# A change to a kernel

A Trainium2 kernel in Tile for eight cores. Each change is traced through the code before it is run; then its result is given, and at the end why.

## The inputs

From the reference program:

~~~python
kernel_name = 'mk_adaln_d1_jaxref_r8_c6b569'
~~~

The reference program's inputs, by name, type and shape, before any split over the cores:

~~~text
L0_attn_x: bfloat16 [16, 256, 256]
L0_attn_Wq: bfloat16 [256, 256]
L0_attn_bq: bfloat16 [256]
L0_attn_Wk: bfloat16 [256, 256]
L0_attn_bk: bfloat16 [256]
L0_attn_Wv: bfloat16 [256, 256]
L0_attn_bv: bfloat16 [256]
L0_attn_Wo: bfloat16 [256, 256]
L0_attn_bo: bfloat16 [256]
L0_attn_spiral_weight: bfloat16 [16]
L0_attn_helix_rotation: bfloat16 [256]
L0_ffn_gate_w: bfloat16 [256, 32]
L0_ffn_wg: bfloat16 [32, 256, 96]
L0_ffn_wu: bfloat16 [32, 256, 96]
L0_ffn_wd: bfloat16 [32, 96, 256]
L0_ffn_sg: bfloat16 [256, 192]
L0_ffn_su: bfloat16 [256, 192]
L0_ffn_sd: bfloat16 [192, 256]
L0_c: bfloat16 [16, 256]
L0_wmod: bfloat16 [256, 1536]
~~~

## The kernel

This version passes the check below.

~~~python
import numpy as np
import concourse.bass as bass
import concourse.tile as tile
from concourse import mybir
from concourse.kernels.custom_comms.mesh import tile_mesh_allgather_device
F32 = mybir.dt.float32
F16 = mybir.dt.float16
BF = mybir.dt.bfloat16
AF = mybir.ActivationFunctionType
ALU = mybir.AluOpType
AX = mybir.AxisListType
ET = mybir.EngineType
NB = 24
def input_shard_spec():
    return {
        "L0_attn_x": (("core_a", "core_b", "hbm"), None, None),
        "L0_c": (("core_a", "core_b", "hbm"), None),
    }
def _const16():
    ident = np.eye(128, dtype=np.float16)
    sel = np.zeros((128, 2, 128), np.float16)
    for e in range(2):
        for i in range(4):
            sel[32 * i + e, e, :] = 1
    ones = np.ones((128, 128), np.float16)
    mask = np.zeros((128, 2), np.float16)
    for e in range(2):
        mask[:, e] = (np.arange(128) // 16) % 2 == e
    return np.concatenate([ident, sel.reshape(128, 256), ones, mask], axis=1)
def kernel(tc, ins, outs):
    nc = tc.nc
    out = outs[0]
    g = {k.replace("L0_attn_", "").replace("L0_ffn_", "").replace("L0_", ""): v for k, v in ins.items()}
    c16_d = nc.inline_tensor(_const16(), name="c16")
    with (
        tc.sbuf_pool(name="sb", bufs=1) as P,
        tc.sbuf_pool(name="wk", bufs=2) as W,
        tc.psum_pool(name="ps", bufs=1) as PS,
        tc.manual_schedule(engines={ET.PE, ET.Activation, ET.DVE, ET.Pool, ET.SP}),
    ):
        xs = P.tile([128, 4, 256], BF, name="xs")
        cT = P.tile([128, 2, 2], BF, name="cT")
        wmod = P.tile([128, 2, 1536], BF, name="wmod")
        c16 = P.tile([128, 514], F16, name="c16")
        vec = P.tile([128, 6, 2], BF, name="vec")
        wnat = P.tile([128, 4, 2, 256], BF, name="wnat")
        wg = P.tile([128, 2, 32, 96], BF, name="wg")
        wu = P.tile([128, 2, 32, 96], BF, name="wu")
        wd = P.tile([128, 24, 256], BF, name="wd")
        gw = P.tile([128, 2, 32], BF, name="gw")
        sg = P.tile([128, 2, 192], BF, name="sg")
        su = P.tile([128, 2, 192], BF, name="su")
        sd = P.tile([96, 2, 256], BF, name="sd")
        x2d = g["x"].rearrange("b s d -> (b s) d").rearrange("(k p) d -> p k d", p=128)
        wm = g["wmod"].rearrange("(p j) n -> p j n", j=2)
        def wload(n, k):
            nc.sync.dma_start(out=wnat[:, n], in_=g[k].rearrange("(j p) d -> p j d", p=128))
        def vload(eng, n, k):
            eng.dma_start(out=vec[:, n], in_=g[k].rearrange("(j p) -> p j", p=128))
        nc.sync.dma_start(out=xs[:, 0:2], in_=x2d[:, 0:2])
        nc.scalar.dma_start(out=cT[:], in_=g["c"].rearrange("b (p j) -> p b j", j=2))
        nc.gpsimd.dma_start(out=c16[:], in_=c16_d[:])
        nc.scalar.dma_start(out=wmod[:, :, 0:512], in_=wm[:, :, 0:512])
        vload(nc.sync, 0, "helix_rotation")
        wload(0, "Wq")
        sp = g["spiral_weight"]
        for j in range(2):
            nc.gpsimd.dma_start(
                out=vec[:, 5, j:j + 1],
                in_=sp[8 * j:8 * j + 8].unsqueeze(1).to_broadcast([8, 16]),
            )
        wload(1, "Wk")
        vload(nc.sync, 1, "bq")
        vload(nc.sync, 2, "bk")
        wload(2, "Wv")
        nc.sync.dma_start(out=xs[:, 2:4], in_=x2d[:, 2:4])
        vload(nc.sync, 3, "bv")
        vload(nc.sync, 4, "bo")
        nc.sync.dma_start(out=wmod[:, :, 512:1536], in_=wm[:, :, 512:1536])
        wload(3, "Wo")
        for j in range(2):
            nc.sync.dma_start(out=wg[:, j], in_=g["wg"][:, 128 * j:128 * j + 128].rearrange("e p f -> p e f"))
            nc.sync.dma_start(out=wu[:, j], in_=g["wu"][:, 128 * j:128 * j + 128].rearrange("e p f -> p e f"))
        nc.sync.dma_start(out=gw[:], in_=g["gate_w"].rearrange("(j p) n -> p j n", p=128))
        nc.sync.dma_start(out=sg[:], in_=g["sg"].rearrange("(j p) n -> p j n", p=128))
        nc.sync.dma_start(out=su[:], in_=g["su"].rearrange("(j p) n -> p j n", p=128))
        nc.sync.dma_start(out=sd[:], in_=g["sd"].rearrange("(p j) n -> p j n", j=2))
        nc.sync.dma_start(out=wd[:], in_=g["wd"].rearrange("e f d -> (e f) d").rearrange("(p c) d -> p c d", c=24))
        ident = c16[:, 0:128]
        sel = c16[:, 128:384].rearrange("p (e k) -> p e k", e=2)
        ones = c16[:, 384:512]
        mask = c16[:, 512:514]
        nhalf = P.tile([128, 2], F32, name="nhalf")
        warm = P.tile([128, 2], F32, name="warm")
        csF = P.tile([128, 2, 2], F32, name="csF")
        csT = P.tile([128, 2, 2, 2], F16, name="csT")
        y = P.tile([128, 2], F32, name="y")
        yr = P.tile([128, 2], F32, name="yr")
        f = P.tile([128, 2], F32, name="f")
        fE = P.tile([128, 2, 2], F32, name="fE")
        fb = P.tile([128, 2, 2], F32, name="fb")
        b32 = P.tile([128, 4, 2], F32, name="b32")
        mod = P.tile([128, 6, 2, 2], F32, name="mod")
        mlo = P.tile([128, 6, 2, 2], F32, name="mlo")
        WT = P.tile([128, 3, 2, 256], BF, name="WT")
        gaWo = P.tile([128, 2, 2, 256], F16, name="gaWo")
        dgb = P.tile([128, 2, 3, 2, 128], F16, name="dgb")
        gbb = P.tile([128, 2, 256], F32, name="gbb")
        gabo = P.tile([128, 2, 2], F32, name="gabo")
        hT = P.tile([128, 2, 512], F16, name="hT")
        qT = P.tile([128, 2, 2, 2, 256], F16, name="qT")
        kT = P.tile([128, 2, 2, 256], F16, name="kT")
        Va = P.tile([128, 4, 16, 17], F16, name="Va")
        mn = P.tile([128, 2, 2, 2, 128], BF, name="mn")
        aT = P.tile([128, 2, 2, 256], F16, name="aT")
        x2 = P.tile([128, 4, 256], F32, name="x2")
        h2T = P.tile([128, 2, 512], F16, name="h2T")
        C = P.tile([128, 512], BF, name="C")
        ao = P.tile([128, 2, 2, 2, 8, 16], F16, name="ao")
        acB = P.tile([128, 13, 2, 256], BF, name="acB")
        yb = P.tile([128, 4, 256], BF, name="yb")
        allb = P.tile([128, 2, 8, 512], BF, name="allb")
        def pair(nm, *shape, dt=F32):
            t = PS.tile([128, 2048 // mybir.dt.size(dt)], dt, name=nm, tag="p", bufs=8)
            n = int(np.prod(shape))
            names = "abcd"[:len(shape)]
            return t[:, 0:n].rearrange("p (%s) -> p %s" % (" ".join(names), " ".join(names)), **dict(zip(names, shape)))
        nc.vector.memset(warm[:], 0.0)
        nc.gpsimd.memset(nhalf[:], -0.5)
        nc.vector.memset(mn[:], 0.0)
        nc.vector.memset(Va[:, :, :, 16:17], 1.0)
        nc.scalar.activation(warm[:], warm[:], AF.Silu)
        def ln1_stats(b):
            mv = W.tile([128, 2, 2], F32, name="mv1")
            for q in range(2):
                st = W.tile([128, 6], F32, name="st1")
                nc.vector.bn_stats(st[:], xs[:, 2 * b + q])
                nc.vector.bn_aggr(mv[:, q], st[:])
            ve = W.tile([128, 2], F32, name="ve1")
            rs = W.tile([128, 2], F32, name="rs1")
            nc.vector.tensor_scalar(ve[:], mv[:, :, 1], 1e-5, None, ALU.add)
            nc.gpsimd.tensor_tensor(rs[:], ve[:], nhalf[:], ALU.pow)
            return mv, rs
        def ln1_norm(b, mv, rs, eng):
            xh = W.tile([128, 2, 256], F16, name="xh")
            for q in range(2):
                eng.tensor_scalar(xh[:, q], xs[:, 2 * b + q], mv[:, q, 0:1], rs[:, q:q + 1], ALU.subtract, ALU.mult)
            return xh
        def ln1_T(b, xh, dve=False):
            hp = pair("hp", 2, 256, dt=F16)
            for j in range(2):
                for q in range(2):
                    nc.tensor.transpose(hp[:, j, 128 * q:128 * q + 128], xh[:, q, 128 * j:128 * j + 128], ident)
            for j in range(2):
                hb = hT[:, j, 256 * b:256 * b + 256]
                if dve and j == 1:
                    nc.vector.tensor_scalar(hb, hp[:, j], mod[:, 1, j, b:b + 1], mod[:, 0, j, b:b + 1], ALU.mult, ALU.add)
                else:
                    nc.scalar.activation(hb, hp[:, j], AF.Identity, bias=mod[:, 0, j, b:b + 1], scale=mod[:, 1, j, b:b + 1])
        def wT(n, copy):
            wp = pair("wp", 2, 256)
            for jd in range(2):
                for jo in range(2):
                    nc.tensor.matmul(wp[:, jd, 128 * jo:128 * jo + 128], lhsT=wnat[:, n, jo, 128 * jd:128 * jd + 128], rhs=ident, start=True, stop=True)
            copy(WT[:, n], wp)
        def proj(b, T, dve=False):
            hb = hT[:, :, 256 * b:256 * b + 256]
            qk = [pair("qk", 256) for n in range(2)]
            for n in range(2):
                for j in range(2):
                    nc.tensor.matmul(qk[n], lhsT=WT[:, n, j, 128 * T:128 * T + 128], rhs=hb[:, j], start=(j == 0), stop=(j == 1))
            nc.scalar.activation(qT[:, b, T, 0], qk[0], AF.Identity, bias=fb[:, 0, T:T + 1], scale=fE[:, 0, T:T + 1])
            if dve:
                nc.vector.tensor_scalar(qT[:, b, T, 1], qk[0], fE[:, 1, T:T + 1], fb[:, 1, T:T + 1], ALU.mult, ALU.add)
                nc.vector.tensor_scalar(kT[:, b, T], qk[1], b32[:, 1, T:T + 1], None, ALU.add)
            else:
                nc.scalar.activation(qT[:, b, T, 1], qk[0], AF.Identity, bias=fb[:, 1, T:T + 1], scale=fE[:, 1, T:T + 1])
                nc.scalar.activation(kT[:, b, T], qk[1], AF.Identity, bias=b32[:, 1, T:T + 1])
        def proj_v(b):
            vp = pair("vp", 2, 256)
            for k in range(2):
                for j in range(2):
                    nc.tensor.matmul(vp[:, k], lhsT=hT[:, j, 256 * b + 128 * k:256 * b + 128 * k + 128], rhs=WT[:, 2, j], start=(j == 0), stop=(j == 1))
            nc.scalar.copy(Va[:, 2 * b:2 * b + 2, :, 0:16], vp.rearrange("p k (h d) -> p k h d", h=16))
        def S(u, q):
            b, T = u // 2, u % 2
            s = [pair("s", 2, 256) for _ in range(4)]
            for e in range(2):
                for i in range(4):
                    nc.tensor.matmul(s[i][:, e], lhsT=qT[32 * i:32 * i + 32, b, T, e, 128 * q:128 * q + 128], rhs=kT[32 * i:32 * i + 32, b, T], start=True, stop=True)
            mq = mn[:, b, T, q].rearrange("p (i r) -> p i r", r=32)
            for h in range(4):
                nc.vector.tensor_reduce(mq[:, h, 0:2], s[h], axis=AX.X, op=ALU.max, negate=True)
        def M(u):
            b, T = u // 2, u % 2
            mtp = pair("mtp", 256)
            for q in range(2):
                nc.tensor.matmul(mtp[:, 128 * q:128 * q + 128], lhsT=mn[:, b, T, q], rhs=ident, start=True, stop=True)
            mT = W.tile([128, 256], BF, name="mT")
            nc.scalar.copy(mT[:], mtp)
            pT = W.tile([128, 2, 4, 2, 256], F16, name="pT")
            mps[u] = mT, pT
        mps = {}
        def St(u, kb):
            b, T = u // 2, u % 2
            mT, pT = mps[u]
            t = [pair("t", 2, 256) for _ in range(4)]
            for e in range(2):
                for i in range(4):
                    nc.tensor.matmul(t[i][:, e], lhsT=kT[32 * i:32 * i + 32, b, T, 128 * kb:128 * kb + 128], rhs=qT[32 * i:32 * i + 32, b, T, e], start=True, stop=False)
                for i in range(4):
                    nc.tensor.matmul(t[i][:, e], lhsT=sel[32 * i:32 * i + 32, e], rhs=mT[32 * i:32 * i + 32], start=False, stop=True)
            for h in range(4):
                nc.scalar.activation(pT[:, kb, h], t[h], AF.Exp)
        def AV(u):
            b, T = u // 2, u % 2
            pT = mps[u][1]
            av = pair("av", 2, 8, 17)
            for q in range(2):
                for i in range(4):
                    for e in range(2):
                        n = 2 * i + e
                        for kb in range(2):
                            nc.tensor.matmul(av[:, q, n], lhsT=pT[:, kb, i, e, 128 * q:128 * q + 128], rhs=Va[:, 2 * b + kb, 8 * T + n], start=(kb == 0), stop=(kb == 1))
            return av
        def norm(u, av):
            b, T = u // 2, u % 2
            rec = W.tile([128, 2, 8], F32, name="rec")
            nc.vector.reciprocal(rec[:], av[:, :, :, 16])
            nc.vector.tensor_tensor(ao[:, b, T], av[:, :, :, 0:16], rec[:].unsqueeze(3).to_broadcast([128, 2, 8, 16]), ALU.mult)
        def aoT(u):
            b, T = u // 2, u % 2
            ap = pair("ap", 256, dt=F16)
            for q in range(2):
                nc.tensor.transpose(ap[:, 128 * q:128 * q + 128], ao[:, b, T, q].rearrange("p h d -> p (h d)"), ident)
            nc.scalar.activation(aT[:, b, T], ap, AF.Identity, bias=b32[:, 2, T:T + 1])
        def outproj(b):
            xp = pair("xp", 2, 256)
            for q in range(2):
                nc.tensor.matmul(xp[:, q], lhsT=ident, rhs=xs[:, 2 * b + q], start=True, stop=False, skip_group_check=True)
                for jb in range(2):
                    nc.tensor.matmul(xp[:, q, 128 * jb:128 * jb + 128], lhsT=ones, rhs=dgb[:, b, 1, jb], start=False, stop=False, skip_group_check=True)
                for j in range(2):
                    nc.tensor.matmul(xp[:, q], lhsT=aT[:, b, j, 128 * q:128 * q + 128], rhs=gaWo[:, b, j], start=False, stop=(j == 1), skip_group_check=True)
            nc.scalar.copy(x2[:, 2 * b:2 * b + 2], xp)
        def ln2(b):
            mv = W.tile([128, 2, 2], F32, name="mv2")
            for q in range(2):
                st = W.tile([128, 6], F32, name="st2")
                nc.vector.bn_stats(st[:], x2[:, 2 * b + q])
                nc.vector.bn_aggr(mv[:, q], st[:])
            ve = W.tile([128, 2], F32, name="ve2")
            rs = W.tile([128, 2], F32, name="rs2")
            nc.vector.tensor_scalar(ve[:], mv[:, :, 1], 1e-5, None, ALU.add)
            nc.gpsimd.tensor_tensor(rs[:], ve[:], nhalf[:], ALU.pow)
            return mv, rs
        def ln2_norm(b, mv, rs):
            xh = W.tile([128, 2, 256], F16, name="xh2")
            for q in range(2):
                nc.vector.tensor_scalar(xh[:, q], x2[:, 2 * b + q], mv[:, q, 0:1], rs[:, q:q + 1], ALU.subtract, ALU.mult)
            return xh
        def h2(b, xh):
            hp = pair("hp2", 2, 256, dt=F16)
            for j in range(2):
                for q in range(2):
                    nc.tensor.transpose(hp[:, j, 128 * q:128 * q + 128], xh[:, q, 128 * j:128 * j + 128], ident)
            for j in range(2):
                nc.scalar.activation(h2T[:, j, 256 * b:256 * b + 256], hp[:, j], AF.Identity, bias=mod[:, 3, j, b:b + 1], scale=mod[:, 4, j, b:b + 1])
        def logits(b):
            lp = pair("lp", 64)
            for q in range(2):
                for j in range(2):
                    nc.tensor.matmul(lp[:, 32 * q:32 * q + 32], lhsT=h2T[:, j, 256 * b + 128 * q:256 * b + 128 * q + 128], rhs=gw[:, j], start=(j == 0), stop=(j == 1))
            sc = W.tile([128, 2, 32], F32, name="sc")
            nc.scalar.activation(sc[:].rearrange("p q e -> p (q e)"), lp, AF.Exp, scale=-1.0)
            return sc
        def route(b, sc):
            nc.vector.tensor_scalar(sc[:], sc[:], 1.0, None, ALU.add)
            nc.vector.reciprocal(sc[:], sc[:])
            top = W.tile([128, 2, 8], F32, name="top")
            wt = W.tile([128, 2, 32], F32, name="wt")
            den = W.tile([128, 2], F32, name="den")
            wx = W.tile([128, 2, 32, 4], F16, name="wx")
            for q in range(2):
                nc.vector.max(top[:, q], sc[:, q])
            for q in range(2):
                nc.vector.scalar_tensor_tensor(wt[:, q], sc[:, q], top[:, q, 5:6], sc[:, q], ALU.is_ge, ALU.mult, accum_out=den[:, q:q + 1])
            nc.vector.tensor_scalar(den[:], den[:], 1e-20, None, ALU.add)
            nc.vector.reciprocal(den[:], den[:])
            for q in range(2):
                nc.vector.tensor_scalar(wx[:, q], wt[:, q].unsqueeze(2).to_broadcast([128, 32, 4]), den[:, q:q + 1], None, ALU.mult)
            return wx
        def ctr(b, wx):
            cp = pair("cp", 256, dt=F16)
            for q in range(2):
                nc.tensor.transpose(cp[:, 128 * q:128 * q + 128], wx[:, q].rearrange("p e r -> p (e r)"), ident)
            nc.scalar.copy(C[:, 256 * b:256 * b + 256], cp)
        def gated(m):
            sgn = W.tile([128, 2, 2], F32, name="sgn")
            nc.vector.tensor_scalar(sgn[:], mod[:, m], 0.0, 2.0, ALU.is_ge, ALU.mult)
            nc.vector.scalar_tensor_tensor(mod[:, m], mod[:, m], -1.0, mod[:, m], ALU.mult, ALU.max)
            nc.vector.tensor_scalar(mod[:, m], mod[:, m], 0.25, None, ALU.max)
            nc.vector.scalar_tensor_tensor(mod[:, m], sgn[:], -1.0, mod[:, m], ALU.add, ALU.mult)
        def modcols(m0, m1):
            mp = pair("mp", 6, 2, 4)
            for m in range(m0, m1):
                for jb in range(2):
                    for j in range(2):
                        cols = wmod[:, j, 256 * m + 128 * jb:256 * m + 128 * jb + 128]
                        nc.tensor.matmul(mp[:, m, jb], lhsT=cols, rhs=csT[:, j].rearrange("p h b -> p (h b)"), start=(j == 0), stop=(j == 1))
            nc.vector.tensor_copy(mlo[:, m0:m1], mp[:, m0:m1, :, 2:4])
            nc.vector.tensor_tensor(mod[:, m0:m1], mp[:, m0:m1, :, 0:2], mlo[:, m0:m1], ALU.add)
        def diag(b, n, col):
            for jb in range(2):
                nc.gpsimd.tensor_scalar(dgb[:, b, n, jb], ident, col[:, jb, b:b + 1], None, ALU.mult)
        def gawo(b):
            wp = pair("wp", 2, 256)
            for jd in range(2):
                for jo in range(2):
                    nc.tensor.matmul(wp[:, jd, 128 * jo:128 * jo + 128], lhsT=wnat[:, 3, jo, 128 * jd:128 * jd + 128], rhs=dgb[:, b, 0, jo], start=True, stop=True)
            nc.scalar.copy(gaWo[:, b], wp)
        MAGIC = 1.5 * 2.0 ** 23
        mvA, rsA = ln1_stats(0)
        nc.scalar.activation(csF[:], cT[:].rearrange("p b j -> p j b"), AF.Silu)
        nc.vector.tensor_copy(csT[:, :, 0], csF[:])
        nc.vector.tensor_tensor(csT[:, :, 1], csF[:], csT[:, :, 0], ALU.subtract)
        nc.vector.tensor_scalar(y[:], vec[:, 0], 1.0 / np.pi, None, ALU.mult)
        nc.vector.tensor_scalar(yr[:], y[:], MAGIC, -MAGIC, ALU.add, ALU.add)
        nc.vector.tensor_tensor(y[:], y[:], yr[:], ALU.subtract)
        nc.vector.tensor_scalar(y[:], y[:], 0.4999999, -0.4999999, ALU.min, ALU.max)
        nc.scalar.activation(f[:], y[:], AF.Sin, scale=float(2 * np.pi))
        nc.scalar.activation(warm[:], f[:], AF.Exp)
        xhA = ln1_norm(0, mvA, rsA, nc.vector)
        wT(0, nc.vector.tensor_copy)
        modcols(0, 2)
        nc.vector.tensor_scalar(mod[:, 1], mod[:, 1], 1.0, None, ALU.add)
        ln1_T(0, xhA, True)
        wT(1, nc.scalar.copy)
        nc.vector.scalar_tensor_tensor(f[:], f[:], 0.125, vec[:, 5], ALU.mult, ALU.mult)
        nc.vector.tensor_copy(b32[:, 0:2], vec[:, 1:3])
        nc.vector.tensor_tensor(fE[:], f[:].unsqueeze(1).to_broadcast([128, 2, 2]), mask.unsqueeze(2).to_broadcast([128, 2, 2]), ALU.mult)
        nc.vector.tensor_tensor(fb[:], fE[:], b32[:, 0].unsqueeze(1).to_broadcast([128, 2, 2]), ALU.mult)
        proj(0, 0, True)
        proj(0, 1)
        S(0, 0)
        mvB, rsB = ln1_stats(1)
        xhB = ln1_norm(1, mvB, rsB, nc.vector)
        S(0, 1)
        ln1_T(1, xhB)
        wT(2, nc.scalar.copy)
        proj(1, 0)
        S(1, 0)
        proj(1, 1)
        proj_v(0)
        proj_v(1)
        modcols(2, 6)
        M(0)
        gated(2)
        nc.vector.tensor_copy(b32[:, 2:4], vec[:, 3:5])
        for b in range(2):
            nc.vector.tensor_tensor(gabo[:, :, b], mod[:, 2, :, b], b32[:, 3], ALU.mult)
        for b in range(2):
            diag(b, 0, mod[:, 2])
            diag(b, 1, gabo[:])
        gated(5)
        nc.vector.tensor_scalar(mod[:, 4], mod[:, 4], 1.0, None, ALU.add)
        diag(0, 2, mod[:, 5])
        diag(1, 2, mod[:, 5])
        St(0, 0)
        S(1, 1)
        St(0, 1)
        S(2, 0)
        M(1)
        gawo(0)
        St(1, 0)
        norm(0, AV(0))
        S(2, 1)
        St(1, 1)
        aoT(0)
        S(3, 0)
        M(2)
        gawo(1)
        St(2, 0)
        norm(1, AV(1))
        S(3, 1)
        St(2, 1)
        aoT(1)
        outproj(0)
        M(3)
        lA = ln2(0)
        xh2A = ln2_norm(0, *lA)
        St(3, 0)
        norm(2, AV(2))
        h2(0, xh2A)
        St(3, 1)
        aoT(2)
        scA = logits(0)
        wxA = route(0, scA)
        gp = pair("gp", 2, 256)
        for b in range(2):
            for jb in range(2):
                nc.tensor.matmul(gp[:, b, 128 * jb:128 * jb + 128], lhsT=ones, rhs=dgb[:, b, 2, jb], start=True, stop=True)
        nc.scalar.copy(gbb[:], gp)
        norm(3, AV(3))
        ctr(0, wxA)
        def block(b, n, fast=False):
            M_ = 96 if n == 0 else 128
            gu = [pair("gu", 2, 256) for _ in range(2)]
            for z, src, sh in ((0, wg, sg), (1, wu, su)):
                for k in range(2):
                    for j in range(2):
                        if n == 0:
                            lw = sh[:, j, k:192:2]
                        else:
                            lw = src[:, j].rearrange("p e f -> p (e f)")[:, 2 * n - 2 + k:3072:24]
                        nc.tensor.matmul(gu[z][0:M_, k], lhsT=lw, rhs=h2T[:, j, 256 * b:256 * b + 256], start=(j == 0), stop=(j == 1))
            si = W.tile([128, 2, 256], BF, name="si", bufs=3)
            ac = acB[:, n] if b == 1 else W.tile([128, 2, 256], BF, name="ac", bufs=4)[:]
            nc.scalar.activation(si[0:M_], gu[0][0:M_], AF.Silu)
            if n == 0:
                nc.vector.tensor_tensor(ac[0:M_], si[0:M_], gu[1][0:M_], ALU.mult)
            else:
                sj = W.tile([128, 2, 256], BF, name="sj", bufs=3)
                nc.vector.tensor_tensor(sj[:], si[:], gu[1], ALU.mult)
                eng = nc.vector if fast else nc.gpsimd
                eng.tensor_tensor(ac, sj[:], C[:, 256 * b:256 * b + 256].unsqueeze(1).to_broadcast([128, 2, 256]), ALU.mult)
            return ac, M_, n
        def down(ya, blk, qs):
            ac, M_, n = blk
            for k in range(2):
                rhs = sd[:, k] if n == 0 else wd[:, 2 * n - 2 + k]
                for q in qs:
                    nc.tensor.matmul(ya[:, q], lhsT=ac[0:M_, k, 128 * q:128 * q + 128], rhs=rhs, start=(n == 0 and k == 0 and q == 0), stop=(n == 12 and k == 1), skip_group_check=True)
        def final(b, q, ya, eng):
            tb = 2 * b + q
            tmp = W.tile([128, 256], F32, name="tmp")
            nc.vector.tensor_tensor(tmp[:], ya[:, q], gbb[:, b], ALU.mult)
            eng.tensor_tensor(yb[:, tb], tmp[:], x2[:, tb], ALU.add)
        def send(b):
            tile_mesh_allgather_device(tc, allb[:, b], yb[:, 2 * b:2 * b + 2].rearrange("p k d -> p (k d)"), "R p f -> S p R f", replica_groups=[list(range(8))])
            for r in range(8):
                nc.sync.dma_start(out=out[2 * r + b].rearrange("(k p) d -> p k d", p=128), in_=allb[:, b, r].rearrange("p (k d) -> p k d", k=2))
        ya = [pair("ya", 2, 256) for _ in range(2)]
        blks = []
        for n in range(13):
            blks.append(block(0, n))
            if n >= 2:
                down(ya[0], blks[n - 2], (0, 1))
            if n == 0:
                aoT(3)
            if n == 1:
                outproj(1)
                lB = ln2(1)
                xh2B = ln2_norm(1, *lB)
            if n == 3:
                h2(1, xh2B)
            if n == 4:
                scB = logits(1)
                wxB = route(1, scB)
            if n == 6:
                ctr(1, wxB)
        blkB = []
        for n in range(13):
            blkB.append(block(1, n, fast=n > 11))
            if n < 2:
                down(ya[0], blks[11 + n], (0, 1))
            else:
                down(ya[1], blkB[n - 2], (0,))
            if n == 2:
                for q in range(2):
                    final(0, q, ya[0], nc.gpsimd)
        for n in range(11, 13):
            down(ya[1], blkB[n], (0,))
        for n in range(13):
            down(ya[1], blkB[n], (1,))
        for q in range(2):
            final(1, q, ya[1], nc.vector)
        send(0)
        send(1)
~~~

## The check

Each version is built for the chip and then run in the instruction-level simulator with its race detector on. The run must end, and the outputs must be finite and agree with the reference within bounds. A version can fail by a data race, a semaphore race, a deadlock, NaN or inf, wrong values, a read of memory that it has not written, or a refusal by the build. The simulator fills memory that was never written with NaN and refuses most reads of bytes that still belong to an earlier tile. Tile gives a tile its slot at its first write; tiles of one tag take their slots in the order in which the code first writes them, while other ready work may be reordered; a deadlock over slots is found when the kernel is built. The race detector takes semaphore waits and drains, with what follows from them, as order. Queue order serves between TensorE's matmuls and transposes, except in the row-tile case below; on another engine it does not order a compute instruction's write after an earlier compute instruction's read, whatever the distance. It also counts as data races, when nothing orders them, two engines on one PSUM bank and 32-partition quadrant, reads included; two matmuls from different row tiles of one tiling mode into one bank and quadrant; and two Pool instructions in which different Q7 cores both read or both write the same 16 partitions, the cores being counted from each operand's start partition. A wait on an engine's compute instruction covers its earlier compute instructions. Most reads of SBUF or PSUM bytes last written under another tensor's name are refused, padding included.

## Change 1, to the kernel above

~~~diff
--- before.py
+++ after.py
@@ -127,6 +127,8 @@
             return t[:, 0:n].rearrange("p (%s) -> p %s" % (" ".join(names), " ".join(names)), **dict(zip(names, shape)))
         nc.vector.memset(warm[:], 0.0)
         nc.gpsimd.memset(nhalf[:], -0.5)
+        ebase = P.tile([128, 64], F32, name="ebase")
+        nc.gpsimd.memset(ebase[:], float(np.e))
         nc.vector.memset(mn[:], 0.0)
         nc.vector.memset(Va[:, :, :, 16:17], 1.0)
         nc.scalar.activation(warm[:], warm[:], AF.Silu)
@@ -165,14 +167,14 @@
             copy(WT[:, n], wp)
         def proj(b, T, dve=False):
             hb = hT[:, :, 256 * b:256 * b + 256]
-            qk = [pair("qk", 256) for n in range(2)]
-            for n in range(2):
+            qk = [pair("qk", 256) for n in range(3 if dve else 2)]
+            for t, n in zip(qk, (0, 0, 1) if dve else (0, 1)):
                 for j in range(2):
-                    nc.tensor.matmul(qk[n], lhsT=WT[:, n, j, 128 * T:128 * T + 128], rhs=hb[:, j], start=(j == 0), stop=(j == 1))
+                    nc.tensor.matmul(t, lhsT=WT[:, n, j, 128 * T:128 * T + 128], rhs=hb[:, j], start=(j == 0), stop=(j == 1))
             nc.scalar.activation(qT[:, b, T, 0], qk[0], AF.Identity, bias=fb[:, 0, T:T + 1], scale=fE[:, 0, T:T + 1])
             if dve:
-                nc.vector.tensor_scalar(qT[:, b, T, 1], qk[0], fE[:, 1, T:T + 1], fb[:, 1, T:T + 1], ALU.mult, ALU.add)
-                nc.vector.tensor_scalar(kT[:, b, T], qk[1], b32[:, 1, T:T + 1], None, ALU.add)
+                nc.vector.tensor_scalar(qT[:, b, T, 1], qk[1], fE[:, 1, T:T + 1], fb[:, 1, T:T + 1], ALU.mult, ALU.add)
+                nc.vector.tensor_scalar(kT[:, b, T], qk[2], b32[:, 1, T:T + 1], None, ALU.add)
             else:
                 nc.scalar.activation(qT[:, b, T, 1], qk[0], AF.Identity, bias=fb[:, 1, T:T + 1], scale=fE[:, 1, T:T + 1])
                 nc.scalar.activation(kT[:, b, T], qk[1], AF.Identity, bias=b32[:, 1, T:T + 1])
@@ -191,13 +193,13 @@
             mq = mn[:, b, T, q].rearrange("p (i r) -> p i r", r=32)
             for h in range(4):
                 nc.vector.tensor_reduce(mq[:, h, 0:2], s[h], axis=AX.X, op=ALU.max, negate=True)
-        def M(u):
+        def M(u, copy=nc.scalar.copy):
             b, T = u // 2, u % 2
             mtp = pair("mtp", 256)
             for q in range(2):
                 nc.tensor.matmul(mtp[:, 128 * q:128 * q + 128], lhsT=mn[:, b, T, q], rhs=ident, start=True, stop=True)
             mT = W.tile([128, 256], BF, name="mT")
-            nc.scalar.copy(mT[:], mtp)
+            copy(mT[:], mtp)
             pT = W.tile([128, 2, 4, 2, 256], F16, name="pT")
             mps[u] = mT, pT
         mps = {}
@@ -228,12 +230,15 @@
             rec = W.tile([128, 2, 8], F32, name="rec")
             nc.vector.reciprocal(rec[:], av[:, :, :, 16])
             nc.vector.tensor_tensor(ao[:, b, T], av[:, :, :, 0:16], rec[:].unsqueeze(3).to_broadcast([128, 2, 8, 16]), ALU.mult)
-        def aoT(u):
+        def aoT(u, dve=False):
             b, T = u // 2, u % 2
             ap = pair("ap", 256, dt=F16)
             for q in range(2):
                 nc.tensor.transpose(ap[:, 128 * q:128 * q + 128], ao[:, b, T, q].rearrange("p h d -> p (h d)"), ident)
-            nc.scalar.activation(aT[:, b, T], ap, AF.Identity, bias=b32[:, 2, T:T + 1])
+            if dve:
+                nc.vector.tensor_scalar(aT[:, b, T], ap, b32[:, 2, T:T + 1], None, ALU.add)
+            else:
+                nc.scalar.activation(aT[:, b, T], ap, AF.Identity, bias=b32[:, 2, T:T + 1])
         def outproj(b):
             xp = pair("xp", 2, 256)
             for q in range(2):
@@ -242,7 +247,7 @@
                     nc.tensor.matmul(xp[:, q, 128 * jb:128 * jb + 128], lhsT=ones, rhs=dgb[:, b, 1, jb], start=False, stop=False, skip_group_check=True)
                 for j in range(2):
                     nc.tensor.matmul(xp[:, q], lhsT=aT[:, b, j, 128 * q:128 * q + 128], rhs=gaWo[:, b, j], start=False, stop=(j == 1), skip_group_check=True)
-            nc.scalar.copy(x2[:, 2 * b:2 * b + 2], xp)
+            nc.vector.tensor_copy(x2[:, 2 * b:2 * b + 2], xp)
         def ln2(b):
             mv = W.tile([128, 2, 2], F32, name="mv2")
             for q in range(2):
@@ -271,12 +276,16 @@
             for q in range(2):
                 for j in range(2):
                     nc.tensor.matmul(lp[:, 32 * q:32 * q + 32], lhsT=h2T[:, j, 256 * b + 128 * q:256 * b + 128 * q + 128], rhs=gw[:, j], start=(j == 0), stop=(j == 1))
-            sc = W.tile([128, 2, 32], F32, name="sc")
-            nc.scalar.activation(sc[:].rearrange("p q e -> p (q e)"), lp, AF.Exp, scale=-1.0)
-            return sc
+            sc = W.tile([128, 64], F32, name="sc")
+            if b == 0:
+                nc.scalar.activation(sc[:], lp, AF.Exp, scale=-1.0)
+            else:
+                nc.vector.tensor_scalar(sc[:], lp, -1.0, None, ALU.mult)
+                nc.gpsimd.tensor_tensor(sc[:], ebase[:], sc[:], ALU.pow)
+            return sc[:].rearrange("p (q e) -> p q e", q=2)
         def route(b, sc):
-            nc.vector.tensor_scalar(sc[:], sc[:], 1.0, None, ALU.add)
-            nc.vector.reciprocal(sc[:], sc[:])
+            nc.vector.tensor_scalar(sc, sc, 1.0, None, ALU.add)
+            nc.vector.reciprocal(sc, sc)
             top = W.tile([128, 2, 8], F32, name="top")
             wt = W.tile([128, 2, 32], F32, name="wt")
             den = W.tile([128, 2], F32, name="den")
@@ -297,19 +306,25 @@
             nc.scalar.copy(C[:, 256 * b:256 * b + 256], cp)
         def gated(m):
             sgn = W.tile([128, 2, 2], F32, name="sgn")
-            nc.vector.tensor_scalar(sgn[:], mod[:, m], 0.0, 2.0, ALU.is_ge, ALU.mult)
-            nc.vector.scalar_tensor_tensor(mod[:, m], mod[:, m], -1.0, mod[:, m], ALU.mult, ALU.max)
-            nc.vector.tensor_scalar(mod[:, m], mod[:, m], 0.25, None, ALU.max)
-            nc.vector.scalar_tensor_tensor(mod[:, m], sgn[:], -1.0, mod[:, m], ALU.add, ALU.mult)
-        def modcols(m0, m1):
+            nc.gpsimd.tensor_scalar(sgn[:], mod[:, m], 0.0, 2.0, ALU.is_ge, ALU.mult)
+            nc.gpsimd.tensor_scalar(sgn[:], sgn[:], -1.0, None, ALU.add)
+            nc.gpsimd.tensor_tensor(mod[:, m], sgn[:], mod[:, m], ALU.mult)
+            nc.gpsimd.tensor_scalar(mod[:, m], mod[:, m], 0.25, None, ALU.max)
+            nc.gpsimd.tensor_tensor(mod[:, m], sgn[:], mod[:, m], ALU.mult)
+        def modcols(m0, m1, eng):
             mp = pair("mp", 6, 2, 4)
             for m in range(m0, m1):
                 for jb in range(2):
                     for j in range(2):
                         cols = wmod[:, j, 256 * m + 128 * jb:256 * m + 128 * jb + 128]
                         nc.tensor.matmul(mp[:, m, jb], lhsT=cols, rhs=csT[:, j].rearrange("p h b -> p (h b)"), start=(j == 0), stop=(j == 1))
-            nc.vector.tensor_copy(mlo[:, m0:m1], mp[:, m0:m1, :, 2:4])
-            nc.vector.tensor_tensor(mod[:, m0:m1], mp[:, m0:m1, :, 0:2], mlo[:, m0:m1], ALU.add)
+            if eng is nc.vector:
+                nc.vector.tensor_copy(mlo[:, m0:m1], mp[:, m0:m1, :, 2:4])
+                nc.vector.tensor_tensor(mod[:, m0:m1], mp[:, m0:m1, :, 0:2], mlo[:, m0:m1], ALU.add)
+            else:
+                mS = P.tile([128, 6, 2, 4], F32, name="mS")
+                nc.scalar.copy(mS[:, m0:m1], mp[:, m0:m1])
+                nc.gpsimd.tensor_tensor(mod[:, m0:m1], mS[:, m0:m1, :, 0:2], mS[:, m0:m1, :, 2:4], ALU.add)
         def diag(b, n, col):
             for jb in range(2):
                 nc.gpsimd.tensor_scalar(dgb[:, b, n, jb], ident, col[:, jb, b:b + 1], None, ALU.mult)
@@ -332,68 +347,68 @@
         nc.scalar.activation(warm[:], f[:], AF.Exp)
         xhA = ln1_norm(0, mvA, rsA, nc.vector)
         wT(0, nc.vector.tensor_copy)
-        modcols(0, 2)
+        modcols(0, 2, nc.vector)
         nc.vector.tensor_scalar(mod[:, 1], mod[:, 1], 1.0, None, ALU.add)
-        ln1_T(0, xhA, True)
-        wT(1, nc.scalar.copy)
         nc.vector.scalar_tensor_tensor(f[:], f[:], 0.125, vec[:, 5], ALU.mult, ALU.mult)
         nc.vector.tensor_copy(b32[:, 0:2], vec[:, 1:3])
         nc.vector.tensor_tensor(fE[:], f[:].unsqueeze(1).to_broadcast([128, 2, 2]), mask.unsqueeze(2).to_broadcast([128, 2, 2]), ALU.mult)
         nc.vector.tensor_tensor(fb[:], fE[:], b32[:, 0].unsqueeze(1).to_broadcast([128, 2, 2]), ALU.mult)
+        ln1_T(0, xhA, True)
+        wT(1, nc.scalar.copy)
+        mvB, rsB = ln1_stats(1)
         proj(0, 0, True)
         proj(0, 1)
+        xhB = ln1_norm(1, mvB, rsB, nc.vector)
         S(0, 0)
-        mvB, rsB = ln1_stats(1)
-        xhB = ln1_norm(1, mvB, rsB, nc.vector)
         S(0, 1)
         ln1_T(1, xhB)
         wT(2, nc.scalar.copy)
         proj(1, 0)
+        proj_v(0)
         S(1, 0)
         proj(1, 1)
-        proj_v(0)
         proj_v(1)
-        modcols(2, 6)
-        M(0)
+        modcols(2, 6, nc.gpsimd)
+        nc.gpsimd.tensor_copy(b32[:, 2:4], vec[:, 3:5])
         gated(2)
-        nc.vector.tensor_copy(b32[:, 2:4], vec[:, 3:5])
         for b in range(2):
-            nc.vector.tensor_tensor(gabo[:, :, b], mod[:, 2, :, b], b32[:, 3], ALU.mult)
+            nc.gpsimd.tensor_tensor(gabo[:, :, b], mod[:, 2, :, b], b32[:, 3], ALU.mult)
+        nc.gpsimd.tensor_scalar(mod[:, 4], mod[:, 4], 1.0, None, ALU.add)
         for b in range(2):
             diag(b, 0, mod[:, 2])
             diag(b, 1, gabo[:])
         gated(5)
-        nc.vector.tensor_scalar(mod[:, 4], mod[:, 4], 1.0, None, ALU.add)
         diag(0, 2, mod[:, 5])
         diag(1, 2, mod[:, 5])
+        M(0)
         St(0, 0)
         S(1, 1)
         St(0, 1)
         S(2, 0)
         M(1)
-        gawo(0)
         St(1, 0)
         norm(0, AV(0))
+        gawo(0)
         S(2, 1)
         St(1, 1)
         aoT(0)
         S(3, 0)
         M(2)
-        gawo(1)
         St(2, 0)
         norm(1, AV(1))
+        gawo(1)
         S(3, 1)
         St(2, 1)
-        aoT(1)
+        aoT(1, True)
+        M(3, nc.vector.tensor_copy)
+        St(3, 0)
         outproj(0)
-        M(3)
         lA = ln2(0)
+        norm(2, AV(2))
         xh2A = ln2_norm(0, *lA)
-        St(3, 0)
-        norm(2, AV(2))
+        St(3, 1)
+        aoT(2, True)
         h2(0, xh2A)
-        St(3, 1)
-        aoT(2)
         scA = logits(0)
         wxA = route(0, scA)
         gp = pair("gp", 2, 256)
@@ -401,8 +416,6 @@
             for jb in range(2):
                 nc.tensor.matmul(gp[:, b, 128 * jb:128 * jb + 128], lhsT=ones, rhs=dgb[:, b, 2, jb], start=True, stop=True)
         nc.scalar.copy(gbb[:], gp)
-        norm(3, AV(3))
-        ctr(0, wxA)
         def block(b, n, fast=False):
             M_ = 96 if n == 0 else 128
             gu = [pair("gu", 2, 256) for _ in range(2)]
@@ -447,17 +460,22 @@
             if n >= 2:
                 down(ya[0], blks[n - 2], (0, 1))
             if n == 0:
-                aoT(3)
+                a3 = AV(3)
+                norm(3, a3)
             if n == 1:
+                ctr(0, wxA)
+                aoT(3, True)
+            if n == 2:
                 outproj(1)
                 lB = ln2(1)
                 xh2B = ln2_norm(1, *lB)
-            if n == 3:
+            if n == 4:
                 h2(1, xh2B)
-            if n == 4:
+            if n == 5:
                 scB = logits(1)
+            if n == 6:
                 wxB = route(1, scB)
-            if n == 6:
+            if n == 8:
                 ctr(1, wxB)
         blkB = []
         for n in range(13):
~~~

### Trace

1. The hunks, in diff order.
   - Setup: adds `ebase` [128,64] F32 in pool `sb`, written by a Pool memset.
   - `proj`: with `dve` it takes three "p" tiles (q twice, k once) so that ScalarE and VectorE read different banks.
   - `M` takes a `copy` function. `aoT` gains a VectorE branch. `outproj` evacuates on VectorE.
   - `logits`: `sc` becomes [128,64] and a view is returned. For b=1 it negates on VectorE and does the pow on Pool. `route` uses the view.
   - `gated` moves to Pool in five instructions on `sgn` and `mod[:, m]`.
   - `modcols` gains `eng`. The Pool form adds `mS` [128,6,2,4] F32.
   - Main order: the rotation scalars, `ln1_stats(1)`, `ln1_norm(1)`, `proj_v(0)`, `M(0)`, `gawo`, `outproj(0)`, `M(3)` and `h2(0)` move.
   - `norm(3, AV(3))` and `ctr(0, wxA)` leave the place before the block loop.
   - Block loop: `AV(3)` and `norm` go to n==0, `ctr(0)` and `aoT(3)` to n==1, `outproj(1)` and `ln2(1)` to n==2, `h2(1)` to 4, `logits(1)` to 5, `route(1)` to 6, `ctr(1)` to 8.

2. `ebase`: is it written before its read? `nc.gpsimd.memset(ebase[:], float(np.e))` covers all 64 columns, and the only reader is `nc.gpsimd.tensor_tensor(sc[:], ebase[:], sc[:], ALU.pow)` much later. Both operands are in SBUF, as Pool needs. The value is e^(-x), which equals the former `Exp` with scale -1. The negation reads `lp` in PSUM on VectorE, which is legal.

3. `proj` with dve: `zip(qk, (0, 0, 1))` fills qk[0] and qk[1] with q and qk[2] with k. The readers are ScalarE on qk[0], VectorE on qk[1] and qk[2]. In the other branch qk has two tiles for (0, 1), and the reads of qk[0] and qk[1] match. Three banks of eight are used, and all are read inside the function. The values are unchanged.

4. `M` and `aoT`: `copy(mT[:], mtp)` writes BF to SBUF on either engine. In `aoT`, `ap` is F16 in PSUM and is read by VectorE; narrow reads from PSUM are allowed, since the Trainium skill's PSUM page restricts only the write dtype. The result goes to `aT` in SBUF. `b32[:, 2, T:T + 1]` is a [128,1] F32 scalar, written by the Pool copy before the first `aoT`. This closes.

5. `outproj`: `nc.vector.tensor_copy(x2[:, 2 * b:2 * b + 2], xp)` has one PSUM input and an F32 SBUF output of the same shape.

6. `gated` on Pool: take mod = -0.1. The first line gives sgn 0, the second -1, the product is 0.1, the max gives 0.25 and the last product is -0.25. For mod = 0.4: sgn 2, then 1, 0.4, 0.4, 0.4. These match the old results. All operands start at partition 0, so each Q7 core reads only its own 16 partitions.

7. `modcols(2, 6, nc.gpsimd)`: `nc.scalar.copy(mS[:, m0:m1], mp[:, m0:m1])` copies groups 2 to 5, all eight columns of each, which the matmuls wrote. Pool then adds columns 0:2 and 2:4 of `mS`, never touching PSUM. Is anything of `mod` read before it is written? `gated(2)`, `gabo`, the `mod[:, 4]` addition, the `diag` calls and `gated(5)` come after it in code. `mod[:, 3]` and `mod[:, 4]` are read in `h2`, later still. Both halves of `mod` have a writer.

8. Rotation scalars: `f`, `b32[:, 0:2]`, `fE` and `fb` are now computed before `ln1_T(0)` and still before `proj(0, 0)`. `mvB` takes the second `mv1` slot, and `mvA` was consumed by `ln1_norm(0)`.

9. PSUM slots of tag "p", bufs=8: can a moved call strand a slot? `S` and `St` use four tiles and read them before returning; `M`, `aoT`, `outproj` and `gawo` use one. `AV` leaves one, which `norm` reads at once. In the loop, `ya[0]` is first written at n=2 and stays live; `block` adds two. The peak stays under eight, with every release earlier in code than the need.

10. `pT` and `mT`, bufs=2: pT(2) is first written in `St(2, 0)`, after `AV(0)` read pT(0). pT(3) is first written in `St(3, 0)`, after `AV(1)`. `AV(2)` follows `St(3, 0)` and uses the other slot. `AV(3)` at n==0 reads pT(3) with no further `pT` allocated. mT(3) follows the last reader of mT(1), `St(1, 1)`. No cycle arises.

11. The removed `ctr(0, wxA)`: who writes `C` before the first read? The only writer of `C` is `nc.scalar.copy(C[:, 256 * b:256 * b + 256], cp)` in `ctr`. `C` is `P.tile([128, 512], BF, name="C")` and no memset covers it.
    - Trip n=0: `blks.append(block(0, 0))` takes the `n == 0` branch and does not read `C`. Then `AV(3)` and `norm` follow.
    - Trip n=1: the first statement is `blks.append(block(0, n))`. With n=1 it takes the `else` branch, which issues `eng.tensor_tensor(ac, sj[:], C[:, 256 * b:256 * b + 256]...)`, with `eng` being `nc.gpsimd`. Columns 0:256 are read. Only after `block` returns does `if n == 1:` call `ctr(0, wxA)`.
    - Trip n=2: `C[:, 0:256]` has been written by then, so this read is sound.

12. Could scheduling put the `ctr` copy first? Dependencies follow the order in which the code issues accesses. In that order the Pool read comes before the ScalarE write, so the edge recorded is write-after-read: the copy waits for the read. Every engine is also in `manual_schedule`. Nothing can deliver the routed weights to block(0, 1); the read meets 256 columns of bytes that were never written. If it got through, the NaN would pass through `ac` of block 1 into `down(ya[0], ...)` at n=3.

13. The other half: `ctr(1, wxB)` at n==8 lies in the first loop, before any `block(1, n)` reads `C[:, 256:512]`. `h2(1)` at n==4 also precedes them. `wx` has two slots for two tiles, and `wxA` is read at n==1. `outproj(1)` at n==2 follows `aoT(3)` at n==1. These are sound.

14. Weighing. The slot counts, Pool operands, `gated` arithmetic and new tiles close. One fault is certain on every schedule: `block(0, 1)` reads `C[:, 0:256]` before its only writer is issued. The forecast is a refused read of unwritten memory, with NaN as the less likely label for the same fault.

Verdict before the run: it reads memory that it has not written, or goes out of bounds (chance of passing: 3 in 100).

### Result

The version read memory that it had not written, or went out of bounds.

~~~text
concourse.bass_interp.WorkerFailure: Worker process crashed during simulation: 1 (exit code 1), 2 (exit code 1), 3 (exit code 1), 4 (exit code 1), 5 (exit code 1), 6 (exit code 1), 7 (exit code 1), 8 (exit code 1)
Worker 1 raised RuntimeError: Attempt to read data for sbuf tensor C_169 (id: 44) accessed memory that's uninitialized
(The other workers' errors are in this exception's `raised`, and on stderr.)
~~~

## Trying a fix

Step 11 found this fault. The message's sbuf tensor `C_169` is `C`, and its uninitialized bytes are columns 0:256, read by `block(0, 1)`; workers 1 to 8 failed. The repair must issue `ctr(0, wxA)` before that read, and the n == 0 branch does so.

~~~diff
--- before.py
+++ after.py
@@ -463,6 +463,6 @@
                 a3 = AV(3)
                 norm(3, a3)
+                ctr(0, wxA)
             if n == 1:
-                ctr(0, wxA)
                 aoT(3, True)
             if n == 2:
~~~

The copy into `C[:, 0:256]` now precedes `block(0, 1)`, and `route(0, scA)` has already written `wxA`. `cp` takes one of eight PSUM slots after `gu` and `av` have their readers, before `ya[0]` is first written. The second half of `C` is written at n == 8, before its readers. The remaining risk is a fault that the early stop hid, such as a race or values from the Pool pow; none appears in the code. Chance of passing: 91 in 100.

The patched version passed the check.

The patched version passed, which confirms that `ctr(0, wxA)` before `block(0, 1)` suffices in the simulator; it was not run on a chip. It cures the fault and keeps the rest of change 1. Given up is the placement of that call after block 1's matmuls: the `cp` transposes, which wait for `wxA`, now precede them in TensorE's program order. The passing run tested all the other hunks together, none alone.

## Why change 1 failed

The rule is written before read: a tile needs the writer of the wanted value issued ahead of the reader, because Tile takes dependencies in issue order and makes a later writer wait for that reader. A memset of `C` would only let the early read through with the wrong value. It comes from the code and the refused read. By the code, a chip would multiply block 1 by leftover SBUF bytes and send wrong sums for batch 0; not run. Before the change, `ctr(0, wxA)` standing ahead of the loop protected these lines.

The trace in hindsight. The forecast was right, and by the real cause. Steps 11 and 12 decided it, and both hold: trip n=1 reads before `ctr`, and scheduling cannot rescue it. The result settles which label applies: the uninitialized read was refused before any NaN travelled. The patched version keeps the new `proj`, `gated`, `modcols` and `logits` and passes, which supports the closings in steps 2 to 10 and 13 for the check. Step 9 stated its peak without a full tally. No step rested on left-out lines.

To carry over. When a producer call is moved into a loop trip, compare it with every consumer inside helper functions called earlier in that same trip, and find the first trip whose branch really reads the buffer.
